# A change to a kernel

A Trainium2 kernel in raw Bass. Each change is traced through the code before it is run; then its result is given, and at the end why.

## The inputs

From the reference program:

~~~python
kernel_name = 'mk_xattn_ffn_d2_seqx_r8_87b434'
~~~

The reference program's inputs, by name, type and shape:

~~~text
x: float32 [32, 64, 512]
ctx_4096: float32 [32, 64, 512]
L0_xattn_Wq: float32 [512, 4096]
L0_xattn_bq: float32 [4096]
L0_xattn_Wkv: float32 [512, 2048]
L0_xattn_bkv: float32 [2048]
L0_xattn_Wo: float32 [4096, 512]
L0_xattn_bo: float32 [512]
L0_ffn_gate_w: float32 [512, 8]
L0_ffn_up_w: float32 [512, 1024]
L0_ffn_down_w: float32 [1024, 512]
L0_ffn_fc1_w: float32 [512, 256]
L0_ffn_fc2_w: float32 [256, 512]
L0_ffn_expert_w: float32 [256, 256]
L0_ffn_ln_gamma: float32 [512]
L0_ffn_ln_beta: float32 [512]
L1_xattn_wq: float32 [512, 512]
L1_xattn_wk: float32 [128, 512]
L1_xattn_wv: float32 [128, 512]
L1_xattn_wo: float32 [512, 512]
L1_xattn_ln_w: float32 [512]
L1_ffn_W_gate: float32 [512, 8]
L1_ffn_b_gate: float32 [8]
L1_ffn_W_e: float32 [8, 512, 512]
L1_ffn_b_e: float32 [8, 512]
~~~

## The kernel

This version passes the check below. Parts that the changes do not touch are left out, as marked.

~~~python
from contextlib import ExitStack
import concourse.bass as bass
from concourse import mybir
F32 = mybir.dt.float32
F16 = mybir.dt.float16
U32 = mybir.dt.uint32
ACT = mybir.ActivationFunctionType
ALU = mybir.AluOpType
AX = mybir.AxisListType
ds = bass.ds
P = 128
D = 512
KC = D // P
NTOK = 32 * 64
NT = NTOK // P
NC = 4
CH = NTOK // NC
TC = CH // P
BC = CH // 64
NG = 8
HG = 4
# ... lines 22 to 27 left out
UN = 1.0 / WS
UN2 = UN * UN
PS = 64.0
SC0 = UN2 * P ** -0.5
SC1 = UN2 * HD1 ** -0.5
# ... lines 33 to 36 left out
def w(eng, sem, value):
    if not (isinstance(value, int) and value <= 0):
# ... lines 39 to 41 left out
def build(nc, x, ctxT, wB, wX, biasB, bo, gam, bet, lnw, be, bg, w_split, out):
    with ExitStack() as stack:
# ... lines 44 to 47 left out
        banks = [stack.enter_context(nc.psum_tensor(f"bank{i}", [P, 512], F32))[:, :] for i in range(8)]
        banks16 = [b.bitcast(F16) for b in banks]
        X = sb("X", NT * D, F32).rearrange("p (t d) -> p t d", t=NT)
        CT = sb("CT", NC * 2 * KC * CH).rearrange("p (c s k n) -> p c s k n", c=NC, s=2, k=KC)
# ... lines 52 to 80 left out
        XT = R1.rearrange("p (c s k n) -> p c s k n", c=NC, s=2, k=KC)
        GW = 10240
# ... lines 83 to 91 left out
        oT = R4[:, 9216:13312].rearrange("p (s h n) -> p s h n", s=2, h=HG)
# ... lines 93 to 112 left out
        ks = R4[:, 6144:7168].rearrange("p (g j s d) -> p g j s d", g=NG, j=2, s=4)
        qT1 = R4[:, 7168:9216].rearrange("p (b t l) -> p b t l", b=2, t=16)
        kT1 = R4[:, 9216:10240].rearrange("p (g n) -> p g n", g=NG)
# ... lines 116 to 124 left out
        x_in = [sem(f"x_in{c}") for c in range(NC)]
# ... lines 126 to 130 left out
        id_zero, id_ready, bias_ready, bo_added = sem("id_zero"), sem("id_ready"), sem("bias_ready"), sem("bo_added")
        n_bn, n_mv, n_arg, n_ln, n_r0, n_a, n_a2, n_b, n_r = (sem("n_" + s) for s in "bn mv arg ln r0 a a2 b r".split())
        n_xn, n_hi, n_lo, n_turned, n_stored = (sem("n_" + s) for s in "xn hi lo turned stored".split())
        p_mm, p_hi, p_lo = sem("p_mm"), sem("p_hi"), sem("p_lo")
        s_mm, s_max, s_sub, s_exp, s_sum, s_rec, s_prob, s_phi, s_plo = (
            sem("s_" + s) for s in "mm max sub exp sum rec prob phi plo".split())
        t_mm, t_ev = sem("t_mm"), sem("t_ev")
        o_mm, o_hi, o_lo = sem("o_mm"), sem("o_hi"), sem("o_lo")
        y_mm, y_add = sem("y_mm"), sem("y_add")
        u_mm, u_rel, u_sq, u_hi, u_lo = (sem("u_" + s) for s in "mm rel sq hi lo".split())
        g_mm, g_top, g_sum = sem("g_mm"), sem("g_top"), sem("g_sum")
        f_mm, f_rt, f_y, f_t, f_g, f_b, f_add = (sem("f_" + s) for s in "mm rt y t g b add".split())
# ... lines 143 to 148 left out
        a_to, a_toev, a_y, a_add = (sem("a_" + s) for s in "to toev y add".split())
# ... lines 150 to 168 left out
        def _(sp):
# ... lines 170 to 176 left out
            def kp(k):
                return k[1] if isinstance(k, tuple) else k % 2
# ... lines 179 to 190 left out
            for c in range(2, NC):
# ... lines 192 to 197 left out
            def spare(k, x, conv_before):
                piece(k, wX[ds(x, 1)].rearrange("a p n -> (a p) n") if not isinstance(x, int) else wX[x], conv_before)
            def store(x, conv):
                sp.wait_ge(w_lo, conv + 1)
                dst = w_split[ds(x, 1)].rearrange("a p n -> (a p) n") if not isinstance(x, int) else w_split[x]
                sp.dma_start(dst, staged).then_inc(st_out, 16)
            spare(EX0, 0, EX0 - 1)
            with sp.Fori(0, 3) as i:
                for par in range(2):
                    for j in range(5):
                        k = 5 * par + j
                        slot, before = (None, (k + 1) % 2), i * 10 + (10 + k)
                        if j < 3:
                            a, b = cuts[j]
                            piece(slot, wB[ds(i * 2 + 2 + par, 1), :, a:b].rearrange("a p n -> (a p) n"), before)
                        else:
                            spare(slot, i * 4 + (2 * par + j - 2), before)
                        if j == 0:
                            store(i * 4 + 2 * par, before)
                        if j == 4:
                            store(i * 4 + (2 * par + 1), before)
# ... lines 219 to 223 left out
            sp.wait_ge(bo_added, NT)
# ... lines 225 to 247 left out
            sp.wait_ge(n_lo, NT + TC)
# ... lines 249 to 251 left out
            sp.wait_ge(u_mm, 12 * NC)
            expert(4)
            expert(5)
            sp.wait_ge(f_mm, 2 * NT)
            for e in (2, 3, 6, 7):
                expert(e)
            with sp.Fori(0, NT) as n:
                sp.wait_ge(x_done, n + 1)
                sp.dma_start(out[ds(n * P, P), :], X[:, ds(n, 1), :].rearrange("p a d -> p (a d)")).then_inc(out_done, 16)
            sp.wait_ge(out_done, 16 * NT)
        @block.gpsimd
        def _(pool):
# ... lines 264 to 270 left out
            def split(conv, src, hi, lo, scale=WS, row_scale=None):
# ... lines 272 to 279 left out
                g.tensor_scalar(hi, src, 1.0, 1.0, ALU.mult, ALU.mult).then_inc(w_hi, 1)
                pool.wait_ge(w_hi, conv + 1)
                g.tensor_tensor(lo, src, hi, ALU.subtract).then_inc(w_lo, 1)
# ... lines 283 to 286 left out
            def split_fine(conv, src, hi, lo, scale):
# ... lines 288 to 296 left out
                for q in cuts:
                    last = g.tensor_scalar(hi[:, q], src[:, q], 1.0, 1.0, ALU.mult, ALU.mult)
                last.then_inc(w_hi, 1)
                pool.wait_ge(w_hi, conv + 1)
                for q in cuts:
                    last = g.tensor_tensor(lo[:, q], src[:, q], hi[:, q], ALU.subtract)
# ... lines 303 to 309 left out
            def group_piece(k, slot, arrivals, par, j):
                alone(pool, raw_in[slot], arrivals * 16)
                off, n = ((0, 2048), (4096, 1024), (6144, 2048))[j]
                hi, lo = halves(R2, GW * par + off, n)
                split(k, raw[:, slot, 0:n], hi, lo)
            def add_bo(c):
                for t in range(c * TC, (c + 1) * TC):
                    pool.wait_ge(n_xn, t + 1)
                    g.tensor_tensor(X[:, t, :], X[:, t, :], bob, ALU.add).then_inc(bo_added, 1)
# ... lines 319 to 337 left out
            def spare_piece(conv, slot, arrivals, stored, row_scale=None):
                alone(pool, raw_in[slot], arrivals * 16)
                src, hi, lo = raw[:, slot, :], staged[:, 0:2048], staged[:, 2048:4096]
# ... lines 341 to 350 left out
                g.tensor_scalar(hi, src, 1.0, 1.0, ALU.mult, ALU.mult).then_inc(w_hi, 1)
                pool.wait_ge(w_hi, conv + 1)
                g.tensor_tensor(lo, src, hi, ALU.subtract).then_inc(w_lo, 1)
# ... lines 354 to 357 left out
            pool.wait_ge(n_lo, NT)
            spare_piece(EX0, EX0 % 2, EX0 // 2 - 1, None, row_scale=lnwT)
            with pool.Fori(0, 3) as i:
                for par in range(2):
                    pool.wait_ge(y_mm, i * 32 + 16 * (par + 1))
                    for j in range(5):
                        k = 5 * par + j
                        conv, slot, arrivals = i * 10 + (11 + k), (k + 1) % 2, i * 5 + ((11 + k) // 2 - 1)
                        if j < 3:
                            group_piece(conv, slot, arrivals, par, j)
                        else:
                            spare_piece(conv, slot, arrivals, i * 4 + (2 * par + j - 2))
# ... lines 370 to 372 left out
            pool.wait_ge(u_mm, 12 * NC)
            pool.wait_ge(g_mm, NC)
            g.memset(ks[:, :, :, 3, :], 0.0).then_inc(z_ready, 1)
            g.memset(qs[:, :, 3, :], 0.0).then_inc(z_ready, 1)
            pool.wait_ge(f_mm, 2 * NT)
            pool.wait_ge(n_lo, 2 * NT + 1)
# ... lines 379 to 381 left out
            def add_experts(n):
                for e in range(1, NE):
# ... lines 384 to 386 left out
                    g.tensor_tensor(acc, acc, tmp[:, e % 2, :], ALU.add).then_inc(e_acc, 1)
                pool.wait_ge(e_acc, n * (NE - 1) + NE - 1)
                xt = X[:, ds(n, 1), :].rearrange("p a d -> p (a d)")
                g.tensor_tensor(xt, xt, acc, ALU.add).then_inc(x_done, 1)
            add_experts(0)
            with pool.Fori(1, NT) as n:
                add_experts(n)
        def newton(dve, s, k, n, sem_r0, sem_a, sem_a2, sem_b, sem_r):
# ... lines 395 to 400 left out
            nc.vector.tensor_scalar(a_, b_, -0.5, 1.5, ALU.mult, ALU.add).then_inc(sem_b, 1)
# ... lines 402 to 416 left out
        def chunk_var(dve, c):
# ... lines 418 to 421 left out
            nc.vector.tensor_scalar(croot[:, 0:TC], cmv[:, :, 1], EPS, None, ALU.add).then_inc(n_arg, 1)
# ... lines 423 to 426 left out
        def chunk_xn(dve, n, t, xt, buf):
            if t >= 2:
                dve.wait_ge(n_lo, n - 1)
            nc.vector.tensor_scalar(buf[:, t % 2, :], xt, cmv[:, t, 0:1], croot[:, 5 * TC + t:5 * TC + t + 1],
                                    ALU.subtract, ALU.mult).then_inc(n_xn, 1)
        def tile_lo(dve, n, par, src, turned=None):
            dve.wait_ge(n_hi, n + 1)
            w(dve, n_turned, n - 1 if turned is None else turned)
            nc.vector.tensor_tensor(xs[:, par, 1, :], src, xs[:, par, 0, :], ALU.subtract).then_inc(n_lo, 1)
        def tile_hi(act, n, par, src, turned=None):
            act.wait_ge(n_xn, n + 1)
            w(act, n_turned, n - 1 if turned is None else turned)
            nc.scalar.activation(xs[:, par, 0, :], src, ACT.Copy).then_inc(n_hi, 1)
        def tile_turn(pe, n, par, bank, stored):
            pe.wait_ge(n_lo, n + 1)
            w(pe, n_stored, stored)
            for sk in range(2 * KC):
                last = pe.transpose(banks16[bank][:, sk * P:(sk + 1) * P],
                                    xs[:, par, sk // KC, (sk % KC) * P:(sk % KC + 1) * P], ident)
# ... lines 446 to 450 left out
        def norm_stats(dve, n, par, xt, rms=False):
            s = stat[:, 16 * par:16 * par + 16]
            nc.vector.bn_stats(s[:, 0:6], xt).then_inc(n_bn, 1)
# ... lines 454 to 456 left out
            nc.vector.tensor_scalar(s[:, 8:9], s[:, 7:8], 1.0 + EPS if rms else 1.0, EPS * EPS if rms else EPS,
                                    ALU.mult, ALU.add).then_inc(n_arg, 1)
        def norm_root(act, n, par):
            root(act, stat[:, 16 * par + 8:16 * par + 14], 1, n - 24, n_arg, n_ln, n_r0)
        def norm_apply(dve, n, par, xt, buf):
            s = stat[:, 16 * par:16 * par + 16]
            newton(dve, s[:, 8:14], 1, n - 24, n_r0, n_a, n_a2, n_b, n_r)
            nc.vector.tensor_scalar(buf, xt, s[:, 6:7], s[:, 13:14], ALU.subtract, ALU.mult).then_inc(n_xn, 1)
        def attn_stat(n):
            return n * 2 + 30 if not isinstance(n, int) or n > 1 else 32 + n
        def ffn_stat(n):
            return n * 2 + 35 if not isinstance(n, int) or n < NT - 2 else 48 + n
        def attn_turn(n):
            return n * 2 + 31 if not isinstance(n, int) or n > 0 else 32
        def ffn_turn(n):
            return n * 2 + 34 if not isinstance(n, int) or n < NT - 1 else 63
        def n_is_first(n):
            return isinstance(n, int) and n == 0
        def has(n, back):
            return not isinstance(n, int) or 0 <= n - back < NT
        def x_tile(n):
            return X[:, n, :] if isinstance(n, int) else X[:, ds(n, 1), :].rearrange("p a d -> p (a d)")
        @block.tensor
        def _(pe):
            pe.wait_ge(id_ready, 1)
            def group3(dst, pairs, incs, last_needs=None):
                m = len(pairs) * len(PASSES)
                k = 0
                for a, b in pairs:
                    if k == m - len(PASSES) and last_needs is not None:
                        pe.wait_ge(*last_needs)
                    for sa, sb_ in PASSES:
                        last = pe.matmul(dst, a(sa), b(sb_), start=(k == 0), stop=(k == m - 1))
                        k += 1
                if incs is not None:
                    last.then_inc(incs, 1)
                return last
            def b_proj(s, c, par, j, place=None):
                n = s * 6 + (j if place is None else place)
                w(pe, p_lo, n - 1)
                if isinstance(s, int) and 0 < s < NC and j == 4:
                    pe.wait_ge(w_lo, s + 4)
                if j < 5:
                    W_ = WBq[par] if j < 4 else WBkv[par]
                    src = XT if j < 4 else CT
                    cols = slice(j * P, (j + 1) * P) if j < 4 else slice(0, P)
                    group3(banks[j % 2], [(lambda p, k=k: W_[:, p, k, cols], lambda p, k=k: src[:, c, p, k, :])
                                          for k in range(KC)], p_mm)
                else:
                    for t in range(TC):
                        last = group3(banks[1][:, t * P:(t + 1) * P],
                                      [(lambda p, k=k: CT[:, c, p, k, t * P:(t + 1) * P],
                                        lambda p, k=k: WBkv[par][:, p, k, P:2 * P]) for k in range(KC)], None)
                    last.then_inc(p_mm, 1)
            def b_scores(s, hf):
                for blk in range(8):
                    b, hp = 4 * hf + blk // 2, blk % 2
                    last = group3(banks[2 + hf][:, blk * 64:(blk + 1) * 64],
                                  [(lambda p: qT[:, p, b, 2 * hp:2 * hp + 2, :].rearrange("p h l -> p (h l)"),
                                    lambda p: kT[:, p, b * 64:(b + 1) * 64])], None)
                last.then_inc(s_mm, 1)
            def b_turn(s, hf):
                pe.wait_ge(s_plo, s * 2 + hf + 1)
                for blk in range(8):
                    last = pe.transpose(banks16[4 + hf][:, blk * P:(blk + 1) * P],
                                        PPb[:, 8 * hf + blk].rearrange("p s m -> p (s m)"), ident)
                last.then_inc(t_mm, 1)
            def b_pv(s, jb):
                pe.wait_ge(t_ev, s * 2 + jb // 2 + 1)
                if jb == 0:
# ... lines 527 to 532 stand in the diff
                    for p in range(2):
                        last = pe.matmul(out_v[:, :, bb, :], V[:, b, p, :],
# ... lines 535 to 544 stand in the diff
                if kind == UP:
                    pe.wait_ge(u_rel, c * 8 + m + 1)
                else:
                    pe.wait_ge(u_lo, c * 12 + q + 1)
            def ffn_job(c, q):
                kind, m = JOBS[q]
                if q >= 2:
                    bank_read(c, q - 2)
                if isinstance(c, int) and c == 0 and kind != UP:
                    pe.wait_ge(*((fc1_in, 16) if kind == FC1 else (ex_in, 32)))
                wt, src, n = {UP: (Wup, T1, KC), FC1: (Wfc1, T1, KC), EX: (Wex, xlT, 2)}[kind]
                if q == 5:
                    for t in range(TC):
                        mm = group3(banks[5][:, t * NE:(t + 1) * NE],
                                    [(lambda p, k=k: T1[:, p, k, t * P:(t + 1) * P],
                                      lambda p, k=k: Wg0[:, p, k, :]) for k in range(KC)], None)
                    mm.then_inc(g_mm, 1)
                    pe.wait_ge(u_lo, c * 12 + 4)
                group3(banks[q % 2], [(lambda p, k=k: wt[:, p, k, m * P:(m + 1) * P], lambda p, k=k: src[:, p, k, :])
                                      for k in range(n)], u_mm)
            def b_step(s, c, par, last, norm=None, split=None):
                def turn(t):
                    if norm is not None:
                        tile_turn(pe, norm + t, t % 2, 2 + t % 2, norm + t - 1)
# ... lines 569 to 578 stand in the diff
                    b_pv(s, 1)
                    turn(0)
                    turn(1)
                    b_pv(s, 2)
                    b_pv(s, 3)
                    b_out(s, par, 0)
                    b_out(s, par, 1)
                    turn(2)
                    turn(3)
                    b_out(s, par, 2)
                    b_out(s, par, 3)
                    pe.wait_ge(n_stored, norm + TC)
                    return
                def proj(j):
# ... lines 593 to 615 stand in the diff
            pe.wait_ge(ctx_lo, 1)
            pe.wait_ge(z_ready, 1)
            for place, j in enumerate(FIRST):
                if place == 2:
                    for t in range(TC):
                        tile_turn(pe, t, t % 2, 2 + t % 2, t - 1)
                    pe.wait_ge(n_stored, TC)
                    pe.wait_ge(w0_lo, 2)
                if place == 4:
                    pe.wait_ge(w0_lo, 3)
                b_proj(0, 0, 0, j, place)
                if place >= 4:
                    for t in (0, 1) if place == 4 else (2, 3):
                        tile_turn(pe, TC + t, t % 2, 2 + t % 2, TC + t - 1)
            pe.wait_ge(n_stored, 2 * TC)
            for s in range(NC):
                b_step(s, s, 0, False, (s + 2) * TC if s < 2 else None, conv_of_group(1, 2) + 1 if s == NC - 1 else None)
            with pe.Fori(0, 3) as i:
                for k in range(8):
                    split = i * 10 + (conv_of_group(2 + k // NC, 2) + 1) if k % NC == NC - 1 else None
                    b_step(i * 8 + (NC + k), k % NC, 1 - k // NC, False, None, split)
            for s in range(28, 32):
                b_step(s, s % NC, 1, s == 31, NT if s == 31 else None)
            def ffn_chunk(c, last):
                for q in range(12):
                    ffn_job(c, q)
                for t in range(TC):
                    if t >= 2:
                        pe.wait_ge(f_y, c * TC + t - 1)
                    bd, bf = (6, 7) if t % 2 == 0 else (2, 3)
                    tt = slice(t * P, (t + 1) * P)
                    if t == 0 and isinstance(c, int):
                        pe.wait_ge(dn_in, 32)
                        pe.wait_ge(fc2_in, 16)
                    if t == 0:
                        pe.wait_ge(u_lo, c * 12 + 11)
                    group3(banks[bd], [(lambda p, k=k: hT[:, p, k, tt], lambda p, k=k: Wdn[:, p, k, :])
                                       for k in range(INT // P)], f_mm, (u_lo, c * 12 + 12) if t == 0 else None)
                    group3(banks[bf], [(lambda p, k=k: eoT[:, p, k, tt], lambda p, k=k: Wfc2[:, p, k, :])
                                       for k in range(2)], f_mm)
                    n = c * TC + NT + TC
                    if last and t == 0:
                        tile_turn(pe, 32, 0, 4, 32)
                    elif not last and t < 2:
                        for u in (2 * t, 2 * t + 1):
                            tile_turn(pe, n + u, u % 2, 4 + u % 2, n + (u - 1))
                if not last:
                    pe.wait_ge(n_stored, n + TC)
            pe.wait_ge(up_in, 32)
            ffn_chunk(0, False)
            with pe.Fori(1, NC - 1) as c:
                ffn_chunk(c, False)
            ffn_chunk(NC - 1, True)
            def project(n, ctx_t, tt):
                pe.wait_ge(n_stored, attn_turn(n) + 1)
                group3(banks[0], [(lambda p, k=k: tt[:, p, k, :], lambda p, k=k: Wq1[:, p, k, :]) for k in range(KC)], a_q)
                group3(banks[1][:, 0:256], [(lambda p, k=k: ctx_t(p, k), lambda p, k=k: Wkv1[:, p, k, :])
# ... lines 673 to 680 left out
            def turn_k(n):
                pe.wait_ge(a_kdup, n + 1)
                for g in range(NG):
# ... lines 684 to 709 left out
            def weigh_v(n, b):
# ... lines 711 to 713 left out
                for blk in range(16):
                    g = blk % NG
# ... lines 716 to 727 left out
            def output(n):
                pe.wait_ge(a_toev, n + 1)
                group3(banks[0], [(lambda p, qu=qu: oT1[:, 2 * p + qu // 2, qu % 2, :], lambda p, qu=qu: Wo1[:, p, qu, :])
                                  for qu in range(4)], a_y)
            def gate(n, tt):
                pe.wait_ge(n_stored, ffn_turn(n) + 1)
                group3(banks[7][:, 0:NE], [(lambda p, k=k: tt[:, p, k, :], lambda p, k=k: Wg1[:, p, k, :])
                                           for k in range(KC)], r_mm)
            def expert(n, e, tt):
                if isinstance(n, int) and n == 0:
                    pe.wait_ge(we_in[e], 16)
                if not (isinstance(n, int) and n == 0 and e < 2):
                    pe.wait_ge(e_bias, n * NE + e - 1 if e > 0 else n * NE)
                group3(banks[2 + e % 2], [(lambda p, k=k: tt[:, p, k, :], lambda p, k=k: We[e][:, p, k, :])
# ... lines 742 to 806 left out
            for n in range(NT - 2, NT):
                attn_step(n, n % 2, ctx_tile(n + 1) if n < NT - 1 else None)
            n = NT - 1
# ... lines 810 to 816 left out
        def _(act):
# ... lines 818 to 828 left out
            def bias_col(g, a):
                return biases[:, ds(g + a, 1)] if not isinstance(g, int) else biases[:, g + a:g + a + 1]
            def proj_hi(s, g, j, place=None):
                alone(act, p_mm, s * 6 + (j if place is None else place) + 1)
                if j < 4:
                    sc.activation(qT[:, 0, :, j, :], banks[j % 2].rearrange("p (b l) -> p b l", l=64), ACT.Identity, bias=bias_col(g * HG, j)).then_inc(p_hi, 1)
                elif j == 4:
                    sc.activation(kT[:, 0, :], banks[0], ACT.Identity, bias=bias_col(g, 32)).then_inc(p_hi, 1)
                else:
                    v = banks[1].rearrange("p (t d) -> p t d", t=TC)
                    for odd in range(2):
                        for half in range(2):
                            last = sc.activation(V[64 * half:64 * half + 64, odd:BC:2, 0, :],
                                                 v[64 * odd:64 * odd + 64], ACT.Copy, scale=UN)
                    last.then_inc(p_hi, 1)
            def o_part(s, g, jb):
                alone(act, o_mm, s * 4 + jb + 1)
                sc.activation(oT[:, 0, :, jb * P:(jb + 1) * P], banks[6 + jb % 2].rearrange("p (h n) -> p h n", h=HG), ACT.Identity,
                              bias=bias_col(g, 40)).then_inc(o_hi, 1)
            def b_step(s, g, gn, last, norm=None):
                def proj(j):
                    if not last:
                        proj_hi(s + 1, gn, j)
                def hi(t):
                    if norm is not None:
                        tile_hi(act, norm + t, t % 2, xnB[:, t % 2, :])
                def turned_x(t):
                    if norm is not None and norm < NT:
                        x_turned(norm + t, t)
                    elif norm is not None:
                        tile_store(act, norm + t, 2 + t % 2, T1[:, :, :, t * P:(t + 1) * P].rearrange("p s k n -> p (s k) n"))
                def exp(hf):
                    act.wait_ge(s_sub, s * 2 + hf + 1)
                    e = Eb[:, 8 * hf:8 * hf + 8, :]
                    sc.activation(e, e, ACT.Exp, scale=SC0).then_inc(s_exp, 1)
                def phi(hf):
                    act.wait_ge(s_prob, s * 2 + hf + 1)
                    sc.activation(PPb[:, 8 * hf:8 * hf + 8, 0, :], Eb[:, 8 * hf:8 * hf + 8, :], ACT.Copy).then_inc(s_phi, 1)
                def turned(hf):
                    act.wait_ge(t_mm, s * 2 + hf + 1)
                    sc.activation(PTb[:, hf * 1024:(hf + 1) * 1024], banks16[4 + hf], ACT.Copy).then_inc(t_ev, 1)
                if last:
                    chunk_root(act, norm // TC)
                    exp(0)
                    exp(1)
                    phi(0)
                    phi(1)
                    turned(0)
                    turned(1)
                    hi(0)
                    hi(1)
                    o_part(s, g, 0)
                    o_part(s, g, 1)
                    turned_x(0)
                    turned_x(1)
                    o_part(s, g, 2)
                    o_part(s, g, 3)
                    hi(2)
                    hi(3)
                    turned_x(2)
                    turned_x(3)
# ... lines 890 to 898 stand in the diff
                turned(1)
                if norm is not None:
                    chunk_root(act, norm // TC)
                proj(3)
# ... lines 903 to 917 stand in the diff
                cols = slice(256 * h, 256 * h + 256)
                w0_part(WBq[0][:, 0, :, cols], raw_q0.rearrange("p (k n) -> p k n", k=KC)[:, :, cols])
            tile_hi(act, 0, 0, xnB[:, 0, :])
            tile_hi(act, 1, 1, xnB[:, 1, :])
            act.wait_ge(q0_in, 16)
            q0_half(0)
            act.wait_ge(bias_ready, 1)
            proj_hi(0, 0, 4, 0)
            x_turned(0, 0)
            tile_hi(act, 2, 0, xnB[:, 0, :])
            x_turned(1, 1)
            tile_hi(act, 3, 1, xnB[:, 1, :])
            q0_half(1)
            x_turned(2, 2)
            x_turned(3, 3)
            proj_hi(0, 0, 5, 1)
            chunk_root(act, 1)
            proj_hi(0, 0, 0, 2)
            tile_hi(act, 4, 0, xnB[:, 0, :])
            tile_hi(act, 5, 1, xnB[:, 1, :])
            proj_hi(0, 0, 1, 3)
            x_turned(4, 0)
            tile_hi(act, 6, 0, xnB[:, 0, :])
            x_turned(5, 1)
            tile_hi(act, 7, 1, xnB[:, 1, :])
            proj_hi(0, 0, 2, 4)
            proj_hi(0, 0, 3, 5)
            x_turned(6, 2)
            x_turned(7, 3)
            for s in range(NC):
                b_step(s, 0, (s + 1) // NC, False, (s + 2) * TC if s < 2 else None)
            with act.Fori(0, 3) as i:
                for k in range(8):
                    b_step(i * 8 + (NC + k), i * 2 + (1 + k // NC), i * 2 + (1 + (k + 1) // NC), False)
            for s in range(28, 32):
                b_step(s, s // NC, (s + 1) // NC, s == 31, NT if s == 31 else None)
            act.wait_ge(y_mm, NG * NC * TC)
            def y_root(n):
                root(act, ystat[:, 8:14], 1, n, y_arg, y_ln, y_r0)
            def ffn_chunk(c, last):
                for q, (kind, m) in enumerate(JOBS):
                    act.wait_ge(u_mm, c * 12 + q + 1)
                    if kind == UP:
                        sc.activation(rel[:, m % 2, :], banks[q % 2], ACT.Relu, scale=UN).then_inc(u_rel, 1)
                        act.wait_ge(u_sq, c * 8 + m + 1)
                        sc.activation(hT[:, 0, m, :], h32, ACT.Copy).then_inc(u_hi, 1)
                    else:
                        dst = (xlT if kind == FC1 else eoT)[:, 0, m, :]
                        sc.activation(dst, banks[q % 2], ACT.Copy, scale=UN).then_inc(u_hi, 1)
                    if q == 0:
                        if not (isinstance(c, int) and c == 0):
                            y_root(c * TC - 1)
                    if q == 10:
                        if last:
                            norm_root(act, 32, 0)
                        else:
                            chunk_root(act, c + 5)
                n = c * TC + NT + TC
# ... lines 976 to 996 left out
            with act.Fori(1, NC - 1) as c:
                ffn_chunk(c, False)
            ffn_chunk(NC - 1, True)
# ... lines 1000 to 1008 left out
            def project_hi(n):
# ... lines 1010 to 1014 left out
                k = banks[1][:, 0:P].rearrange("p (g d) -> p g d", g=NG)
# ... lines 1016 to 1047 left out
            def attn_step(n, buf):
                one, two, more = has(n, 1), has(n, 2), has(n, -1)
                exponentials(n, 0)
                if n_is_first(n):
                    y_root(NT - 1)
# ... lines 1053 to 1106 left out
            for n in range(NT - 2, NT):
                attn_step(n, n % 2)
            n = NT - 1
# ... lines 1110 to 1115 left out
        def _(dve):
# ... lines 1117 to 1121 left out
            def w0_rest(n, dst, src, hi):
                dve.wait_ge(w0_hi, n)
                v.scalar_tensor_tensor(out=dst, in0=src, scalar=WS, in1=hi, op0=ALU.mult, op1=ALU.subtract).then_inc(w0_lo, 1)
# ... lines 1125 to 1144 left out
            def bias_col(g, a):
                return biases[:, ds(g + a, 1)] if not isinstance(g, int) else biases[:, g + a:g + a + 1]
            def lo(dst, src, bias, hi, done):
                v.scalar_tensor_tensor(out=dst, in0=src, scalar=bias, in1=hi, op0=ALU.add, op1=ALU.subtract).then_inc(done, 1)
            def proj_lo(s, g, j, place=None):
                dve.wait_ge(p_hi, s * 6 + (j if place is None else place) + 1)
                if j < 4:
                    lo(qT[:, 1, :, j, :], banks[j % 2].rearrange("p (b l) -> p b l", l=64), bias_col(g * HG, j), qT[:, 0, :, j, :], p_lo)
                elif j == 4:
                    lo(kT[:, 1, :], banks[0], bias_col(g, 32), kT[:, 0, :], p_lo)
                else:
                    vv = banks[1].rearrange("p (t d) -> p t d", t=TC)
                    for odd in range(2):
                        h = slice(64 * odd, 64 * odd + 64)
                        last = v.scalar_tensor_tensor(out=V[0:64, odd:BC:2, 1, :], in0=vv[h], scalar=UN,
                                                      in1=V[h, odd:BC:2, 0, :], op0=ALU.mult, op1=ALU.subtract)
                    last.then_inc(p_lo, 1)
            def b_step(s, c, g, gn, last, norm=None):
                first = None if norm is None else norm % NT
                def stats():
                    if isinstance(s, int) and s == NG * NC - 2:
                        chunk_stats(dve, NC, x_tile)
                    elif norm is not None:
                        if norm < NT:
                            dve.wait_ge(x_in[norm // TC], 16)
                        chunk_stats(dve, norm // TC, lambda t: x_tile(first + t))
                def xnorm(t):
                    if norm is not None:
                        xn_of(norm + t, t, x_tile(first + t))
                def xlo(t):
                    if norm is not None:
                        lo_of(norm + t, t)
                def proj(j):
                    if not last:
                        proj_lo(s + 1, gn, j)
                def blocks(hf):
                    return slice(8 * hf, 8 * hf + 8)
                def wide(cols):
                    return cols.unsqueeze(2).to_broadcast([P, 8, 64])
                def shift(hf):
                    n = s * 2 + hf + 1
                    S = banks[2 + hf].rearrange("p (k m) -> p k m", m=64)
                    dve.wait_ge(s_mm, n)
                    v.tensor_reduce(smx[:, blocks(hf)], S, AX.X, ALU.max).then_inc(s_max, 1)
                    dve.wait_ge(s_max, n)
                    v.tensor_tensor(Eb[:, blocks(hf), :], S, wide(smx[:, blocks(hf)]), ALU.subtract).then_inc(s_sub, 1)
                def prob(hf):
                    n = s * 2 + hf + 1
                    sums, recs = smx[:, 16 + 8 * hf:24 + 8 * hf], smx[:, 32 + 8 * hf:40 + 8 * hf]
                    dve.wait_ge(s_exp, n)
                    v.tensor_reduce(sums, Eb[:, blocks(hf), :], AX.X, ALU.add).then_inc(s_sum, 1)
                    dve.wait_ge(s_sum, n)
                    v.reciprocal(recs, sums).then_inc(s_rec, 1)
                    dve.wait_ge(s_rec, n)
                    v.scalar_tensor_tensor(out=Eb[:, blocks(hf), :], in0=Eb[:, blocks(hf), :], scalar=PS,
                                           in1=wide(recs), op0=ALU.mult, op1=ALU.mult).then_inc(s_prob, 1)
                def plo(hf):
                    dve.wait_ge(s_phi, s * 2 + hf + 1)
                    v.tensor_tensor(PPb[:, blocks(hf), 1, :], Eb[:, blocks(hf), :], PPb[:, blocks(hf), 0, :],
                                    ALU.subtract).then_inc(s_plo, 1)
                def olo(jb):
                    dve.wait_ge(o_hi, s * 4 + jb + 1)
                    cols = slice(jb * P, (jb + 1) * P)
                    lo(oT[:, 1, :, cols], banks[6 + jb % 2].rearrange("p (h n) -> p h n", h=HG), bias_col(g, 40),
# ... lines 1209 to 1218 stand in the diff
                    add(s - 1, c - 1, 0)
                    shift(1)
                    prob(0)
                    add(s - 1, c - 1, 1)
                    prob(1)
                    plo(0)
                    plo(1)
                    add(s - 1, c - 1, 2)
                    add(s - 1, c - 1, 3)
                    chunk_newton(dve, norm // TC)
                    dve.wait_ge(st_out, 16 * NX)
                    xnorm(0)
                    xnorm(1)
                    xlo(0)
                    xlo(1)
                    olo(0)
                    olo(1)
                    xnorm(2)
                    xnorm(3)
                    olo(2)
                    olo(3)
                    add(s, c, 0)
                    xlo(2)
                    xlo(3)
# ... lines 1243 to 1260 stand in the diff
                    chunk_newton(dve, norm // TC)
                xnorm(0)
# ... lines 1263 to 1283 stand in the diff
            proj_lo(0, 0, 5, 1)
            dve.wait_ge(x_in[1], 16)
            chunk_stats(dve, 1, lambda t: x_tile(TC + t))
            proj_lo(0, 0, 0, 2)
            chunk_newton(dve, 1)
            xn_of(4, 0, x_tile(4))
            xn_of(5, 1, x_tile(5))
            proj_lo(0, 0, 1, 3)
            lo_of(4, 0)
            lo_of(5, 1)
            xn_of(6, 2, x_tile(6))
            xn_of(7, 3, x_tile(7))
            proj_lo(0, 0, 2, 4)
            lo_of(6, 2)
            lo_of(7, 3)
            proj_lo(0, 0, 3, 5)
            for s in range(NC):
                b_step(s, s, 0, (s + 1) // NC, False, (s + 2) * TC if s < 2 else None)
            with dve.Fori(0, 3) as i:
                for k in range(8):
                    b_step(i * 8 + (NC + k), k % NC, i * 2 + (1 + k // NC), i * 2 + (1 + (k + 1) // NC), False)
            for s in range(28, 32):
                b_step(s, s % NC, s // NC, (s + 1) // NC, s == 31, NT if s == 31 else None)
            dve.wait_ge(y_add, 128)
            dve.wait_ge(gb_in, 32)
            def y_stats(n):
                dve.wait_ge(f_y, n + 1)
                v.bn_stats(ystat[:, 0:6], yn).then_inc(y_bn, 1)
                alone(dve, y_bn, n + 1)
                v.bn_aggr(ystat[:, 6:8], ystat[:, 0:6]).then_inc(y_mv, 1)
                dve.wait_ge(y_mv, n + 1)
                v.tensor_scalar(ystat[:, 8:9], ystat[:, 7:8], EPS, None, ALU.add).then_inc(y_arg, 1)
            def y_norm(n):
                newton(dve, ystat[:, 8:14], 1, n, y_r0, y_a, y_a2, y_b, y_r)
                v.tensor_scalar(yn, yn, ystat[:, 6:7], ystat[:, 13:14], ALU.subtract, ALU.mult).then_inc(f_t, 1)
                dve.wait_ge(f_t, n + 1)
                v.tensor_tensor(yn, yn, gamb, ALU.mult).then_inc(f_g, 1)
            def y_add_to_x(n):
                dve.wait_ge(f_g, n + 1)
                v.tensor_tensor(yn, yn, betb, ALU.add).then_inc(f_b, 1)
                dve.wait_ge(f_b, n + 1)
                v.tensor_tensor(x_tile(n), x_tile(n), yn, ALU.add).then_inc(f_add, 1)
            def ffn_chunk(c, last):
                first = isinstance(c, int) and c == 0
                for q, (kind, m) in enumerate(JOBS):
                    if q in (1, 4, 5) and not first:
                        {1: y_stats, 4: y_norm, 5: y_add_to_x}[q](c * TC - 1)
                    if 7 <= q < 11 and not last:
                        v.bn_stats(cbn[:, q - 7, :], x_tile(c * TC + TC + (q - 7))).then_inc(n_bn, 1)
                    if q == 11:
                        if last:
                            norm_stats(dve, 32, 0, x_tile(0), True)
                        else:
                            chunk_var(dve, c + 5)
                    if q == 9:
                        alone(dve, g_mm, c + 1)
                        for t in range(TC):
# ... lines 1341 to 1343 left out
                        for t in range(TC):
                            mm = v.tensor_scalar(rsum[:, t:t + 1], m8[:, t * NE:t * NE + 1],
                                                 m8[:, t * NE + 1:t * NE + 2], UN2, ALU.add, ALU.mult)
# ... lines 1347 to 1360 left out
                m = c * TC + NT + TC
                def xnorm(t):
                    chunk_xn(dve, m + t, t, x_tile(c * TC + TC + t), rel)
                def xlo(t):
                    tile_lo(dve, m + t, t % 2, rel[:, t % 2, :])
# ... lines 1366 to 1368 left out
                else:
                    chunk_newton(dve, c + 5)
                    xnorm(0)
                    xnorm(1)
                    xlo(0)
                    xlo(1)
                    xnorm(2)
                dve.wait_ge(g_sum, c + 1)
                for t in range(TC):
# ... lines 1378 to 1382 left out
                    v.scalar_tensor_tensor(out=yn, in0=banks[bd], scalar=UN, in1=h32, op0=ALU.mult, op1=ALU.add).then_inc(f_y, 1)
# ... lines 1384 to 1386 left out
                    if t == 0 and not last:
                        xlo(2)
                        xnorm(3)
                        xlo(3)
# ... lines 1391 to 1393 left out
            with dve.Fori(1, NC - 1) as c:
                ffn_chunk(c, False)
            ffn_chunk(NC - 1, True)
            def mask_of(n):
                dve.wait_ge(r_mm, n + 1)
                v.scalar_tensor_tensor(out=lgt, in0=banks[7][:, 0:NE], scalar=UN, in1=bgb,
                                       op0=ALU.mult, op1=ALU.add).then_inc(r_lg, 1)
# ... lines 1401 to 1412 left out
                v.tensor_tensor(msk[:, 16:24], msk[:, 0:8], msk[:, 8:16], ALU.add).then_inc(r_mask, 1)
            def expert(n, e):
# ... lines 1415 to 1417 left out
                elif e > 2:
# ... lines 1419 to 1421 left out
                v.scalar_tensor_tensor(out=tmp[:, e % 2, :], in0=banks[2 + e % 2], scalar=UN, in1=beb[:, e, :],
                                       op0=ALU.mult, op1=ALU.add).then_inc(e_bias, 1)
# ... lines 1424 to 1427 left out
            def kv_lo(n):
                dve.wait_ge(a_kvhi, n + 1)
                v.tensor_tensor(ks[:, :, 0, 2, :], banks[1][:, 0:P].rearrange("p (g d) -> p g d", g=NG),
# ... lines 1431 to 1450 left out
            def row_sums(n, b):
                dve.wait_ge(b_exp, n * 2 + b + 1)
                v.tensor_reduce(smx[:, 16:32], E1, AX.X, ALU.add).then_inc(b_sum, 1)
# ... lines 1454 to 1468 left out
            def attn_step(n):
                one, two, more = has(n, 1), has(n, 2), has(n, -1)
                less_max(n, 0)
                if n_is_first(n):
                    y_stats(NT - 1)
# ... lines 1474 to 1485 left out
                if n_is_first(n):
                    y_norm(NT - 1)
# ... lines 1488 to 1496 left out
                if n_is_first(n):
                    y_add_to_x(NT - 1)
# ... lines 1499 to 1519 left out
                xt = x_tile(n)
                v.scalar_tensor_tensor(out=xt, in0=banks[0], scalar=UN2, in1=xt, op0=ALU.mult, op1=ALU.add).then_inc(a_add, 1)
                alone(dve, a_add, n + 1)
                norm_stats(dve, ffn_stat(n), 0, xt, False)
                if one:
                    expert(n - 1, 4)
                norm_apply(dve, ffn_stat(n), 0, xt, yn)
# ... lines 1527 to 1533 left out
            with dve.Fori(2, NT - 2) as n:
                attn_step(n)
            attn_step(NT - 2)
            attn_step(NT - 1)
            ffn_lo(NT - 1)
            for e in (5, 6, 7):
                expert(NT - 2, e)
            mask_of(NT - 1)
            for e in range(NE):
                expert(NT - 1, e)
def kernel(**inputs):
# ... lines 1545 to 1551 left out
    ctxT = np.stack([rows(ctx[c * CH:(c + 1) * CH].T, KC) for c in range(NC)])
    Wq, Wkv, Wo = a["L0_xattn_Wq"], a["L0_xattn_Wkv"], a["L0_xattn_Wo"]
    wB = np.stack([np.concatenate([
        rows(Wq[:, g * 512:(g + 1) * 512], KC),
        rows(np.concatenate([Wkv[:, g * P:(g + 1) * P], Wkv[:, 1024 + g * P:1024 + (g + 1) * P]], 1), KC),
        rows(Wo[g * 512:(g + 1) * 512], HG)], 1) for g in range(NG)])
    biasB = np.concatenate([a["L0_xattn_bq"].reshape(32, P).T, a["L0_xattn_bkv"].reshape(16, P).T], 1)
    wo1 = a["L1_xattn_wo"].T.reshape(NG, 2, 2, HD1, D)
# ... lines 1560 to 1583 left out
~~~

## The check

Each version is built for the chip and then run in the instruction-level simulator with its race detector on. The run must end, and the outputs must be finite and agree with the reference within bounds. A version can fail by a data race, a semaphore race, a deadlock, NaN or inf, wrong values, a read of memory that it has not written, or a refusal by the build. The simulator fills memory that was never written with NaN and refuses most reads of bytes that still belong to an earlier tile.

## Change 1, to the kernel above

~~~diff
--- before.py
+++ after.py
@@ -527,6 +527,8 @@
                     pe.wait_ge(p_lo, s * 6 + 6)
                 if jb >= 2:
                     pe.wait_ge(o_lo, s * 4 + jb - 1)
+                elif not (isinstance(s, int) and s == 0):
+                    pe.wait_ge(y_add, s * 4 + jb - 1)
                 out_v = banks[6 + jb % 2].rearrange("p (h b l) -> p h b l", h=HG, b=2)
                 for bb in range(2):
                     b = 2 * jb + bb
@@ -535,10 +537,10 @@
                                          PTb[:, b * 256:(b + 1) * 256], start=(p == 0), stop=(p == 1))
                 last.then_inc(o_mm, 1)
             def b_out(s, par, t):
-                pe.wait_ge(o_lo, s * 4 + t + 1)
+                pe.wait_ge(o_lo, s * 4 + (3 if t == 0 else 4))
                 if t >= 2:
                     pe.wait_ge(y_add, s * 4 + t - 1)
-                group3(banks[4 + t % 2], [(lambda p, h=h: oT[:, p, h, t * P:(t + 1) * P],
+                group3(banks[6 + t % 2], [(lambda p, h=h: oT[:, p, h, t * P:(t + 1) * P],
                                            lambda p, h=h: WBo[par][:, p, h, :]) for h in range(HG)], y_mm)
             def bank_read(c, q):
                 kind, m = JOBS[q]
@@ -569,10 +571,12 @@
                 pe.wait_ge(p_lo, 6 if isinstance(s, int) and s == 0 else s * 6 + 5)
                 b_scores(s, 0)
                 b_scores(s, 1)
+                def out(t):
+                    if not (isinstance(s, int) and s == 0):
+                        b_out(s - 1, par if c > 0 else 1 - par, t)
                 if last:
                     for t in range(TC):
-                        b_out(s - 1, par, t)
-                    pe.wait_ge(y_add, s * 4)
+                        out(t)
                     b_turn(s, 0)
                     b_turn(s, 1)
                     b_pv(s, 0)
@@ -593,23 +597,26 @@
                     b_proj(s + 1, (c + 1) % NC, par if c < NC - 1 else 1 - par, j)
                 if split is not None:
                     pe.wait_ge(w_lo, split)
-                for j in range(3):
-                    proj(j)
+                out(0)
+                out(1)
+                proj(0)
+                out(2)
+                out(3)
+                proj(1)
+                proj(2)
                 b_turn(s, 0)
                 b_turn(s, 1)
                 proj(3)
                 b_pv(s, 0)
                 b_pv(s, 1)
+                turn(0)
+                turn(1)
                 proj(4)
                 b_pv(s, 2)
                 b_pv(s, 3)
                 proj(5)
-                for t in range(TC):
-                    if not (isinstance(s, int) and s == NG * NC - 2):
-                        b_out(s, par, t)
-                    if t % 2 == 0:
-                        turn(t)
-                        turn(t + 1)
+                turn(2)
+                turn(3)
                 if norm is not None:
                     pe.wait_ge(n_stored, norm + TC)
             pe.wait_ge(w0_lo, 1)
@@ -890,9 +897,9 @@
                     return
                 exp(0)
                 exp(1)
-                proj(0)
                 phi(0)
                 phi(1)
+                proj(0)
                 proj(1)
                 proj(2)
                 turned(0)
@@ -903,15 +910,15 @@
                 o_part(s, g, 0)
                 o_part(s, g, 1)
                 hi(0)
+                hi(1)
                 proj(4)
-                hi(1)
+                turned_x(0)
+                turned_x(1)
+                hi(2)
+                hi(3)
                 o_part(s, g, 2)
                 o_part(s, g, 3)
                 proj(5)
-                turned_x(0)
-                hi(2)
-                turned_x(1)
-                hi(3)
                 turned_x(2)
                 turned_x(3)
             def q0_half(h):
@@ -1209,10 +1216,12 @@
                        oT[:, 0, :, cols], o_lo)
                 def add(s, c, t):
                     dve.wait_ge(y_mm, s * 4 + t + 1)
-                    if isinstance(s, int) and s < NC:
-                        dve.wait_ge(bo_added, s * TC + t + 1)
+                    if t == 0 and isinstance(s, int) and s < NC:
+                        dve.wait_ge(bo_added, (s + 1) * TC)
+                    elif t == 0 and c == NC - 1:
+                        dve.wait_ge(bo_added, NT)
                     xt = x_tile(c * TC + t)
-                    v.scalar_tensor_tensor(out=xt, in0=banks[4 + t % 2], scalar=UN2, in1=xt,
+                    v.scalar_tensor_tensor(out=xt, in0=banks[6 + t % 2], scalar=UN2, in1=xt,
                                            op0=ALU.mult, op1=ALU.add).then_inc(y_add, 1)
                 if last:
                     shift(0)
@@ -1243,18 +1252,22 @@
                     for t in range(1, TC):
                         add(s, c, t)
                     return
-                    for t in range(TC):
-                        add(s, c, t)
-                    return
+                def add_last(t):
+                    if not (isinstance(s, int) and s == 0):
+                        add(s - 1, (c - 1) % NC, t)
                 shift(0)
                 shift(1)
                 prob(0)
-                proj(0)
+                add_last(0)
                 prob(1)
+                add_last(1)
                 plo(0)
                 plo(1)
+                proj(0)
+                add_last(2)
+                add_last(3)
+                stats()
                 proj(1)
-                stats()
                 proj(2)
                 proj(3)
                 if norm is not None:
@@ -1263,21 +1276,16 @@
                 xnorm(1)
                 olo(0)
                 olo(1)
-                proj(4)
                 xlo(0)
                 xlo(1)
+                proj(4)
+                xnorm(2)
+                xnorm(3)
                 olo(2)
                 olo(3)
+                xlo(2)
+                xlo(3)
                 proj(5)
-                xnorm(2)
-                for t in range(TC):
-                    if not (isinstance(s, int) and s == NG * NC - 2):
-                        add(s, c, t)
-                    if t == 0:
-                        xlo(2)
-                    if t == 1:
-                        xnorm(3)
-                        xlo(3)
             dve.wait_ge(bias_ready, 1)
             proj_lo(0, 0, 4, 0)
             q0_rest(1)
~~~

### Trace

1. Hunks in order.
 - `b_pv`: jb 0 and 1 gain `pe.wait_ge(y_add, s * 4 + jb - 1)`, banks 6/7.
 - `b_out`: waits `o_lo` at s*4+3 or +4; output moves from banks 4/5 to 6/7.
 - PE `b_step`: new closure `out(t)` runs `b_out(s - 1, ...)`; the last step loses `y_add, s * 4`.
 - PE body: outs of s-1 stand around proj(0); the turns (banks 2/3) move earlier.
 - ACT: proj(0) after phi; hi and turned_x move.
 - DVE `add`: banks 6/7, `bo_added` waited at t==0 only.
 - DVE body: `add_last` for s-1; stats, xn and xlo move.

2. Does `b_pv` overwrite an unread y in bank 6 or 7? Adds of step s-1 raise y_add from (s-1)*4 to s*4, and t=2, in bank 6, gives s*4-1. pv(s,0) waits for exactly that and pv(s,1) for s*4, which is t=3 in bank 7. For s=1 the values are 3 and 4; for s=4, 15 and 16; for s=31, 123 and 124. s=0 has no earlier y. jb=2 waits o_lo s*4+1, and jb=3 waits s*4+2, so the jb 0/1 contents have been read.

3. Does `b_out` overwrite attention output still being read? `o_lo` s*4+3 means olo(2) has finished. It waited on `o_hi` s*4+3, so both ACT and DVE have left bank 6. s*4+4 says the same of bank 7. For t=2 `y_add` s*4+1 frees bank 6, for t=3 s*4+2 frees bank 7. The PSUM collision rule of the Trainium skill, by bank and quadrant, is met by these waits. Banks 4/5 now serve b_turn alone in these steps; its earlier reader is fenced by `t_ev`, waited in b_pv.

4. Is oT overwritten before the delayed outs read it? o_part(s,0) writes oT after `o_mm` s*4+1. The PE issues out(0..3) of s-1 before pv(s,0), and the Trainium skill (TensorE page) states that matmuls complete in program order. o_mm therefore implies those reads are over. olo writes the low half only after o_hi.

5. Are the weights right? `par if c > 0 else 1 - par`: at s=4, par is 1 and c is 0, giving WBo[0] for s=3; at s=8, par is 0, giving WBo[1] for s=7; at s=28, par is 1, giving 0 for group 6. Could Pool overwrite WBo too soon? It waits `y_mm, i * 32 + 16 * (par + 1)`: 16 is reached only by out(3) of s=3, in step 4. That count still covers every reader of group 0. Group 0's Wo first read is now in step 1, later than before, after the same w_lo 5 wait in proj(4) of step 0.

6. Can the split wait, now before the outs, close a cycle with Pool? Step 7 needs group 2's conversion, which needs y_mm 16, reached in step 4. Step 11 needs y_mm 32, reached in step 8. Step 27 needs 96, group 5, reached in step 24. Step 3 needs group 1, an initial conversion with no y_mm wait in the printed lines. No cycle appears.

7. Bias waits. Step 1's add(0,0,0) waits bo_added 4; step 2 waits 8; step 3 waits 12. Step 4 is symbolic, with c = (0-1)%4 = 3, and takes the `elif`: NT = 16. Each covers all four tiles of its chunk, so the missing waits for t≥1 are covered. The needed n_xn values (4, 8, 12, 16) arrive before the loop or in steps 0 and 1. The Pool position of add_bo is left out, but these waits come no earlier than the old ones.

8. Steady cross-engine order. PE: scores, out0, out1, proj0, out2, out3, proj1, proj2, turns. DVE: shifts, prob0, add0, prob1, add1, plos, proj0, add2, add3. out2 needs add0, which needs out0. DVE proj0 needs ACT proj0, which follows phi(1), which needs prob1, and PE proj0, which precedes out2. add2 follows. b_turn needs plo(1), placed before proj0. All advance.

9. Steps with a norm, s=0 (norm=8). DVE runs xn0, xn1, olo0, olo1, xlo0, xlo1, proj4; ACT runs o0, o1, hi0, hi1, proj4; PE runs pv0, pv1, turn0, turn1, proj4. xlo1 needs hi1, which precedes ACT proj4; turn1 needs xlo1, which precedes DVE proj4. Next xn2 waits n_lo 9, met; hi2 needs xn2 and n_turned 9, met. ACT hi3 then o2; olo2 follows xn3, so no wait loops back. xlo2 and xlo3 need hi2 and hi3. PE proj5 precedes turn2; turn2 needs n_stored 9, given by turned_x(0). turn3 needs n_stored 10. Both are supplied before ACT proj5.

10. Are banks 2/3 free for the earlier turns? The S readers, shift(0) and shift(1), precede plo, and b_turn waited s_plo. Next scores come after `n_stored, norm + TC`. Does ACT's chunk_root before proj(3) get n_arg? DVE stats sits before proj1, so yes.

11. Operands. proj_hi(s+1) writes qT after p_mm, with scores(s) ahead on PE; V is written after proj5, behind pv3. These WAR cases hold.

12. Last step, s=31: b_out(31,0) now waits o_lo 127. PE has issued pv2, pv3 and turns 0, 1. ACT does turned_x(0), turned_x(1), then o2; DVE does xnorm2, xnorm3, olo2. Neither needs b_out(0). Then add(s,c,0) precedes xlo2, and b_out(0) precedes turn2. It ends. The removed y_add 124 is replaced by pv's 123 and 124.

13. stats() at s=30 reads X chunk 0. Its final adds (s=28) run in step 29, y_add 116. pv(29,1) waits 116, then o_mm, o_hi and DVE olo(1) of step 29 follow; the read-after-write is fenced by semaphores. FFN writes to banks 6/7 wait u_lo; the DVE part that feeds it stands behind `y_add, 128`.

14. R4's other views are partly left out. The longer life of oT and the reuse of banks 6/7 are the riskiest new accesses. The y_add waits in b_pv and `o_lo, s * 4 + (3 if t == 0 else 4)` close them. The forecast is a pass, with residual risk in unprinted waits.

Verdict before the run: it passes the check (chance of passing: 86 in 100).

### Result

The version passed the check. It also gave the right result on a Trainium2 chip.

## Why change 1 passed

A near version failed with a data race:

~~~text
PsumBankConflict: PSUM bank conflict (core 0): PE WRITE(bank4) and the earlier DVE READ(bank4) both use PSUM bank 4, partitions 0-31, and nothing orders them: the earlier instruction is DVE instruction #113 and engine PE is only synchronized with DVE instructions through #112.
[cut]
~~~

From that version to this one:

~~~diff
--- before.py
+++ after.py
@@ -1222,5 +1222,5 @@
                         dve.wait_ge(bo_added, NT)
                     xt = x_tile(c * TC + t)
-                    v.scalar_tensor_tensor(out=xt, in0=banks[4 + t % 2], scalar=UN2, in1=xt,
+                    v.scalar_tensor_tensor(out=xt, in0=banks[6 + t % 2], scalar=UN2, in1=xt,
                                            op0=ALU.mult, op1=ALU.add).then_inc(y_add, 1)
                 if last:
~~~

The move of y to banks 6/7 is sound only if `add` reads there too. It does: `in0=banks[6 + t % 2]` matches `group3(banks[6 + t % 2], ...)`. Banks 6/7 are then reused by attention output. `pe.wait_ge(y_add, s * 4 + jb - 1)` orders that: 3 and 4 at s=1, 123 and 124 at s=31. In the other direction, `o_lo` at s*4+3 and s*4+4 protects the outs.

The near version left `add` on `banks[4 + t % 2]`. There `b_turn` writes `banks16[4 + hf]` after only `s_plo`, plus what earlier PE waits cover. PE proj(2) at s=1 waits `p_lo` 13, which is DVE's proj(0) of that step. The next DVE instruction is `add_last(2)`, which in the near version reads bank 4. This fits "DVE instruction #113" against "only synchronized ... through #112". The pair is likely `b_turn(1, 0)` and that add, since the message names no source lines. In this version no `add` touches banks 4/5. ACT's `turned` reads them, and its `t_ev` is waited on in `b_pv` before the next `b_turn`.

The deciding rule, that two engines on one PSUM bank and quadrant must be ordered, is in the message and in the Trainium skill's PSUM page.

The trace in hindsight. The forecast was right. Steps 2 and 3 decided it: y_add frees banks 6/7 for `b_pv`, o_lo frees them for `b_out`, and banks 4/5 are left to `b_turn` in these steps. Recounted and agreeing: o_lo 127 in step 12, y_add 116 in step 13, n_stored 9 and 10 in step 9, and y_mm 16, 32 and 96 in steps 5 and 6. Step 7 rested on the left-out Pool position of `add_bo`, step 6 on unprinted conversions before the loop, and step 14 on the left-out R4 views. The pass settles those doubts for the simulator's run, and the chip gave the right result as well.

To carry over. When a matmul result moves to other PSUM banks, check that every reader moved with it. Then check that each next writer of both the old and the new banks waits on a count covering the last reader.
